# Moving the tail of the post-attention layer norms (chunks 2 and 3) into the start of the feed-forward and mixture-of-experts phases

A Trainium2 kernel in raw Bass, reviewed for correctness before it was run.

## The reference

~~~python
import numpy as np
import jax
import jax.numpy as jnp
def _softmax(x, axis=-1):
    return jax.nn.softmax(x, axis=axis)
def _gelu(x):
    return jax.nn.gelu(x, approximate=True)
def _silu(x):
    return jax.nn.silu(x)
def _sigmoid(x):
    return jax.nn.sigmoid(x)
def _layernorm(x, axis=-1, eps=1e-05):
    m = jnp.mean(x, axis=axis, keepdims=True)
    v = jnp.var(x, axis=axis, keepdims=True)
    return (x - m) / jnp.sqrt(v + eps)
def _scatter_add(tgt, idx, src, axis=0):
    return tgt.at[idx].add(src)
def _segment_sum(src, seg, n):
    return jax.ops.segment_sum(src, seg, n)
kernel_name = 'mk_vit_tower_d2_tok_img1024_r4_e45bf7'
def setup_inputs(seed: int=0):
    np.random.seed(seed)
    _w = jnp.asarray
    def _rec_inputs():
        import jax
        import jax.numpy as jnp
        _rk = jax.random.key(seed)
        x = -0.00016672 + 0.999947 * jax.random.normal(jax.random.fold_in(_rk, 1), (32, 3, 96, 96), jnp.float32)
        return x
    x = _rec_inputs()
    def _L0_tok_setup():
        import jax, jax.numpy as jnp
        import numpy as np
        B, C, H, W = (64, 3, 96, 96)
        P = 16
        HP, WP = (H // P, W // P)
        N = HP * WP
        F = C * P * P
        D = 256
        key = jax.random.key(seed)
        k1, k2, k3, k4, k5 = jax.random.split(key, 5)
        data = jax.random.normal(k1, (B, C, H, W), dtype=jnp.float32)
        lim = 1.0 / np.sqrt(F)
        W_lin = jax.random.uniform(k2, (D, F), minval=-lim, maxval=lim, dtype=jnp.float32)
        b_lin = jax.random.uniform(k3, (D,), minval=-lim, maxval=lim, dtype=jnp.float32)
        class_token = jax.random.normal(k4, (1, 1, D), dtype=jnp.float32)
        position_embeddings = jax.random.normal(k5, (1, N + 1, D), dtype=jnp.float32)
        return {'data': data, 'W_lin': W_lin, 'b_lin': b_lin, 'class_token': class_token, 'position_embeddings': position_embeddings}
    _L0_tok_all = _L0_tok_setup()
    _L0_tok_in = {k: v for k, v in _L0_tok_all.items() if k in ('W_lin', 'b_lin', 'class_token', 'position_embeddings')}
    del _L0_tok_all
    def _L0_attn_setup():
        import jax, jax.numpy as jnp
        import numpy as np
        D_MODEL = 256
        N_HEADS = 16
        D_HEAD = 64
        BATCH = 4
        SEQ = 512
        NEG = -1000000000.0
        key = jax.random.key(seed)
        k1, k2, k3, k4, k5 = jax.random.split(key, 5)
        x = jax.random.normal(k1, (BATCH, SEQ, D_MODEL), dtype=jnp.float32)
        std = 0.02
        wq = jax.random.normal(k2, (N_HEADS, D_HEAD, D_MODEL), dtype=jnp.float32) * std
        wk = jax.random.normal(k3, (N_HEADS, D_HEAD, D_MODEL), dtype=jnp.float32) * std
        wv = jax.random.normal(k4, (N_HEADS, D_HEAD, D_MODEL), dtype=jnp.float32) * std
        wo = jax.random.normal(k5, (D_MODEL, N_HEADS * D_HEAD), dtype=jnp.float32) * std
        return {'x': x, 'wq': wq, 'wk': wk, 'wv': wv, 'wo': wo}
    _L0_attn_all = _L0_attn_setup()
    _L0_attn_in = {k: v for k, v in _L0_attn_all.items() if k in ('wq', 'wk', 'wv', 'wo')}
    del _L0_attn_all
    def _L0_ffn_setup():
        import jax, jax.numpy as jnp
        import numpy as np
        MANT_BITS = 8
        _PWL_X = jnp.linspace(-4.0, 4.0, 33, dtype=jnp.float32)
        _PWL_Y = 0.5 * _PWL_X * (1.0 + jax.lax.erf(_PWL_X / jnp.sqrt(jnp.float32(2.0))))
        def float2fix(x, mantissa_bits):
            s = jnp.float32(2.0 ** mantissa_bits)
            q = jnp.round(x * s) / s
            return x + jax.lax.stop_gradient(q - x)
        def pwlin_gelu_basic(x, mantissa_bits_in, mantissa_bits_out):
            xq = float2fix(x, mantissa_bits_in)
            y = jnp.interp(xq, _PWL_X, _PWL_Y)
            y = jnp.where(xq > 4.0, xq, jnp.where(xq < -4.0, jnp.float32(0.0), y))
            return float2fix(y, mantissa_bits_out)
        key = jax.random.key(seed)
        k_x, k_w1, k_b1, k_w2, k_b2 = jax.random.split(key, 5)
        dim, ff_dim = (256, 1024)
        B, S = (32, 128)
        sc1 = 1.0 / np.sqrt(dim)
        sc2 = 1.0 / np.sqrt(ff_dim)
        return {'x': jax.random.normal(k_x, (B, S, dim), dtype=jnp.float32), 'w1': jax.random.uniform(k_w1, (dim, ff_dim), jnp.float32, -sc1, sc1), 'b1': jax.random.uniform(k_b1, (ff_dim,), jnp.float32, -sc1, sc1), 'w2': jax.random.uniform(k_w2, (ff_dim, dim), jnp.float32, -sc2, sc2), 'b2': jax.random.uniform(k_b2, (dim,), jnp.float32, -sc2, sc2)}
    _L0_ffn_all = _L0_ffn_setup()
    _L0_ffn_in = {k: v for k, v in _L0_ffn_all.items() if k in ('w1', 'b1', 'w2', 'b2')}
    del _L0_ffn_all
    def _L1_attn_setup():
        import jax, jax.numpy as jnp
        import numpy as np
        B, S, D = (2, 512, 256)
        H, DH = (16, 64)
        SCALE = DH ** (-0.5)
        key = jax.random.key(seed)
        ks = jax.random.split(key, 5)
        def w(k, shape):
            return jax.random.normal(k, shape, dtype=jnp.float32) * 0.02
        return {'x': jax.random.normal(ks[0], (B, S, D), dtype=jnp.float32), 'Wq': w(ks[1], (D, H * DH)), 'Wk': w(ks[2], (D, H * DH)), 'Wv': w(ks[3], (D, H * DH)), 'Wo': w(ks[4], (H * DH, D)), 'bo': jnp.zeros((D,), dtype=jnp.float32)}
    _L1_attn_all = _L1_attn_setup()
    _L1_attn_in = {k: v for k, v in _L1_attn_all.items() if k in ('Wq', 'Wk', 'Wv', 'Wo', 'bo')}
    del _L1_attn_all
    def _L1_ffn_setup():
        import jax, jax.numpy as jnp
        import numpy as np
        B, L, D = (4, 256, 256)
        E, H = (8, 1024)
        CAPACITY = 6
        key = jax.random.key(seed)
        ks = jax.random.split(key, 6)
        x = jax.random.normal(ks[0], (B, L, D), dtype=jnp.float32)
        gate_weight = jax.random.normal(ks[1], (E, D), dtype=jnp.float32) * 0.006
        w1 = jax.random.normal(ks[2], (E, H, D), dtype=jnp.float32) * 0.02
        b1 = jnp.zeros((E, H), dtype=jnp.float32)
        w2 = jax.random.normal(ks[3], (E, D, H), dtype=jnp.float32) * 0.02
        b2 = jnp.zeros((E, D), dtype=jnp.float32)
        return {'x': x, 'gate_weight': gate_weight, 'w1': w1, 'b1': b1, 'w2': w2, 'b2': b2}
    _L1_ffn_all = _L1_ffn_setup()
    _L1_ffn_in = {k: v for k, v in _L1_ffn_all.items() if k in ('gate_weight', 'w1', 'b1', 'w2', 'b2')}
    del _L1_ffn_all
    return {'x': x, 'L0_tok_W_lin': _L0_tok_in['W_lin'], 'L0_tok_b_lin': _L0_tok_in['b_lin'], 'L0_tok_class_token': _L0_tok_in['class_token'], 'L0_tok_position_embeddings': _L0_tok_in['position_embeddings'], 'L0_attn_wq': _L0_attn_in['wq'], 'L0_attn_wk': _L0_attn_in['wk'], 'L0_attn_wv': _L0_attn_in['wv'], 'L0_attn_wo': _L0_attn_in['wo'], 'L0_ffn_w1': _L0_ffn_in['w1'], 'L0_ffn_b1': _L0_ffn_in['b1'], 'L0_ffn_w2': _L0_ffn_in['w2'], 'L0_ffn_b2': _L0_ffn_in['b2'], 'L1_attn_Wq': _L1_attn_in['Wq'], 'L1_attn_Wk': _L1_attn_in['Wk'], 'L1_attn_Wv': _L1_attn_in['Wv'], 'L1_attn_Wo': _L1_attn_in['Wo'], 'L1_attn_bo': _L1_attn_in['bo'], 'L1_ffn_gate_weight': _L1_ffn_in['gate_weight'], 'L1_ffn_w1': _L1_ffn_in['w1'], 'L1_ffn_b1': _L1_ffn_in['b1'], 'L1_ffn_w2': _L1_ffn_in['w2'], 'L1_ffn_b2': _L1_ffn_in['b2']}
def reference(x, L0_tok_W_lin, L0_tok_b_lin, L0_tok_class_token, L0_tok_position_embeddings, L0_attn_wq, L0_attn_wk, L0_attn_wv, L0_attn_wo, L0_ffn_w1, L0_ffn_b1, L0_ffn_w2, L0_ffn_b2, L1_attn_Wq, L1_attn_Wk, L1_attn_Wv, L1_attn_Wo, L1_attn_bo, L1_ffn_gate_weight, L1_ffn_w1, L1_ffn_b1, L1_ffn_w2, L1_ffn_b2):
    import jax
    import jax.numpy as jnp
    def _L0_tok_ref(data, W_lin, b_lin, class_token, position_embeddings):
        import jax, jax.numpy as jnp
        import numpy as np
        B, C, H, W = (64, 3, 96, 96)
        P = 16
        HP, WP = (H // P, W // P)
        N = HP * WP
        F = C * P * P
        D = 256
        b = data.shape[0]
        x = data.reshape(b, C, HP, P, WP, P)
        x = x.transpose(0, 2, 4, 1, 3, 5).reshape(b, N, F)
        x = jnp.einsum('bnf,df->bnd', x, W_lin) + b_lin
        cls = jnp.broadcast_to(class_token, (b, 1, D))
        out = jnp.concatenate([cls, x], axis=1) + position_embeddings
        return out
    def _L0_attn_ref(x, wq, wk, wv, wo):
        import jax, jax.numpy as jnp
        import numpy as np
        D_MODEL = 256
        N_HEADS = 16
        D_HEAD = 64
        BATCH = 4
        SEQ = 512
        NEG = -1000000000.0
        b, s, _ = x.shape
        scale = jnp.sqrt(jnp.asarray(D_HEAD, x.dtype))
        q = jnp.einsum('bsd,hed->bhse', x, wq)
        k = jnp.einsum('bsd,hed->bhse', x, wk)
        v = jnp.einsum('bsd,hed->bhse', x, wv)
        scores = jnp.einsum('bhse,bhte->bhst', q, k) / scale
        causal_mask = jnp.triu(jnp.ones((s, s), dtype=bool), k=1)
        scores = jnp.where(causal_mask, jnp.asarray(NEG, scores.dtype), scores)
        weights = jax.nn.softmax(scores, axis=-1)
        heads = jnp.einsum('bhst,bhte->bhse', weights, v)
        concat = heads.transpose(0, 2, 1, 3).reshape(b, s, N_HEADS * D_HEAD)
        return concat @ wo.T
    def _L0_ffn_ref(x, w1, b1, w2, b2):
        import jax, jax.numpy as jnp
        import numpy as np
        MANT_BITS = 8
        _PWL_X = jnp.linspace(-4.0, 4.0, 33, dtype=jnp.float32)
        _PWL_Y = 0.5 * _PWL_X * (1.0 + jax.lax.erf(_PWL_X / jnp.sqrt(jnp.float32(2.0))))
        def float2fix(x, mantissa_bits):
            s = jnp.float32(2.0 ** mantissa_bits)
            q = jnp.round(x * s) / s
            return x + jax.lax.stop_gradient(q - x)
        def pwlin_gelu_basic(x, mantissa_bits_in, mantissa_bits_out):
            xq = float2fix(x, mantissa_bits_in)
            y = jnp.interp(xq, _PWL_X, _PWL_Y)
            y = jnp.where(xq > 4.0, xq, jnp.where(xq < -4.0, jnp.float32(0.0), y))
            return float2fix(y, mantissa_bits_out)
        h = jnp.einsum('bsd,df->bsf', x, w1) + b1
        h = float2fix(h, MANT_BITS)
        h = pwlin_gelu_basic(h, MANT_BITS, MANT_BITS)
        h = float2fix(h, MANT_BITS)
        out = jnp.einsum('bsf,fd->bsd', h, w2) + b2
        return float2fix(out, MANT_BITS)
    def _L1_attn_ref(x, Wq, Wk, Wv, Wo, bo):
        import jax, jax.numpy as jnp
        import numpy as np
        B, S, D = (2, 512, 256)
        H, DH = (16, 64)
        SCALE = DH ** (-0.5)
        b, s, _ = x.shape
        q = (x @ Wq).reshape(b, s, H, DH)
        k = (x @ Wk).reshape(b, s, H, DH)
        v = (x @ Wv).reshape(b, s, H, DH)
        scores = jnp.einsum('bqhd,bkhd->bhqk', q, k) * SCALE
        attn = jax.nn.softmax(scores, axis=-1)
        out = jnp.einsum('bhqk,bkhd->bqhd', attn, v).reshape(b, s, H * DH)
        return out @ Wo + bo
    def _L1_ffn_ref(x, gate_weight, w1, b1, w2, b2):
        import jax, jax.numpy as jnp
        import numpy as np
        B, L, D = (4, 256, 256)
        E, H = (8, 1024)
        CAPACITY = 6
        logits = jnp.einsum('bld,ed->ble', x, gate_weight)
        expert_k = B * L * CAPACITY
        kth_val = jnp.sort(logits.reshape(-1))[expert_k - 1]
        mask = (logits >= kth_val).astype(x.dtype)
        gates = logits * mask
        h = jax.nn.gelu(jnp.einsum('bld,ehd->bleh', x, w1) + b1, approximate=True)
        y = jnp.einsum('bleh,edh->blde', h, w2) + b2.T[None, None]
        out = jnp.einsum('blde,ble->bld', y, gates)
        return out
    h = _L0_tok_ref(x, L0_tok_W_lin, L0_tok_b_lin, L0_tok_class_token, L0_tok_position_embeddings)
    h = h + _L0_attn_ref(_layernorm(h, axis=-1), L0_attn_wq, L0_attn_wk, L0_attn_wv, L0_attn_wo)
    h = h + _L0_ffn_ref(_layernorm(h, axis=-1), L0_ffn_w1, L0_ffn_b1, L0_ffn_w2, L0_ffn_b2)
    h = h + _L1_attn_ref(_layernorm(h, axis=-1), L1_attn_Wq, L1_attn_Wk, L1_attn_Wv, L1_attn_Wo, L1_attn_bo)
    h = h + _L1_ffn_ref(_layernorm(h, axis=-1), L1_ffn_gate_weight, L1_ffn_w1, L1_ffn_b1, L1_ffn_w2, L1_ffn_b2)
    return h
_drawn_inputs = setup_inputs
def setup_inputs(seed=0):
    import zlib
    import numpy as np
    out = dict(_drawn_inputs(seed))
    spreads = {'L1_attn_bo': (0.0, 0.1), 'L1_ffn_b1': (0.0, 0.8), 'L1_ffn_b2': (0.0, 0.552)}
    factors = {'L0_tok_b_lin': 2.977,
     'L0_attn_wq': 8.0,
     'L0_attn_wk': 8.0,
     'L0_ffn_b1': 5.296,
     'L0_ffn_b2': 3.683,
     'L1_attn_Wq': 8.0,
     'L1_attn_Wk': 8.0,
     'L1_ffn_gate_weight': 3.015,
     'L1_ffn_w1': 3.628,
     'L1_ffn_w2': 3.337}
    for name, (base, spread) in spreads.items():
        noise = np.random.default_rng([zlib.crc32(name.encode()), seed]).standard_normal(out[name].shape)
        drawn = base * np.exp(spread * noise) if base else spread * noise
        out[name] = jnp.asarray(drawn.astype(out[name].dtype))
    for name, factor in factors.items():
        out[name] = (out[name] * factor).astype(out[name].dtype)
    return out
~~~

## The kernel before

This version passed the check below.

Parts that the change does not touch are left out, as marked.

~~~python
from contextlib import ExitStack
import concourse.bass as bass
from concourse import mybir
F32 = mybir.dt.float32
F32R = mybir.dt.float32r
BF16 = mybir.dt.bfloat16
I32 = mybir.dt.int32
ALU = mybir.AluOpType
ACT = mybir.ActivationFunctionType
AX_X = mybir.AxisListType.X
P = 128
B, C, IMG, PATCH = 32, 3, 96, 16
SIDE = IMG // PATCH
TOK = SIDE * SIDE + 1
D = 256
KD = D // P
KF = C * PATCH * PATCH // P
HEADS, DH = 16, 64
HD = HEADS * DH
KO = HD // P
FF = 1024
KH = FF // P
E = 8
TOPK = 4 * 256 * 6
NLOG = B * TOK * E
GI = 3
GW = GI * TOK + 1
NG = -(-B // GI)
NTOK = [min(GI, B - g * GI) * TOK for g in range(NG)]
T = (NG - 1) * GW + NTOK[-1]
VLAG = 2
LAG = 3
GC = 3
CW = GC * GW
NC = -(-NG // GC)
CHUNKS = [(c * CW, min(CW, T - c * CW)) for c in range(NC)]
MW = 2 * -(-T // (2 * NC))
MCHUNKS = [(c * MW, min(MW, T - c * MW)) for c in range(NC)]
GROUPS = [list(range(c * GC, min((c + 1) * GC, NG))) for c in range(NC)]
QH = 4
NQ = HEADS // QH
QUADS = [(c, g, t) for c in range(NC) for g in GROUPS[c] for t in range(NQ)]
EPS = 1e-5
UNIT = 256.0
MAGIC = 1.5 * 2.0 ** 23
KNOT = 64.0
MAGIC_KNOT = MAGIC * KNOT
BL = 32
BIG = 3.4028234663852886e38
S_POS = 0
S_CLS = S_POS + KD * TOK
S_BLIN = S_CLS + KD
S_BO = S_BLIN + KD
# ... lines 54 to 57 left out
S_GATE = S_B2M + KD * E
S_END = S_GATE + KD * E
SPLITS = 4
NP = KH * NC // 2
PIECE = KD * 1024
WSLOTS = 4
def vit_tower(nc, x, w_lin, weights, small, ident_in, mask_in, b1_in, out):
    with ExitStack() as ctx:
        def sb(name, shape, dt=F32):
            return ctx.enter_context(nc.sbuf_tensor(name, shape, dt))
        def sem(name):
            return ctx.enter_context(nc.semaphore(name))
# ... lines 70 to 110 left out
        bank = {n: ctx.enter_context(nc.psum_tensor(n, [P, 512], F32))
                for n in ("D0", "D1", "S0", "S1", "T0", "T1", "O0", "O1")}
        BD = [bank["D0"], bank["D1"]]
        BS = [bank["S0"], bank["S1"]]
        BT = [bank["T0"], bank["T1"]]
        BO = [bank["O0"], bank["O1"]]
        BH = BD + BS
# ... lines 118 to 189 left out
        FIRST_W = 1 + NC
        NSTART = FIRST_W + 2
        NPIECE = FIRST_W + len(weights)
# ... lines 193 to 227 left out
        W_QKVO = [0, 6]
        W_FF, W_MOE = 4, 10
# ... lines 230 to 394 left out
        def _(pe):
# ... lines 396 to 410 left out
            NORMED = [h_set, h_attn[0], h_ff, h_attn[1]]
            def mean(n, c):
                a, w = CHUNKS[c]
                pe.wait_ge(NORMED[n], KD * (c + 1))
# ... lines 415 to 419 left out
                mm.then_inc(ln_mean[n], 1)
            def variance(n, c):
                a, w = CHUNKS[c]
                pe.wait_ge(ln_sq[n], c + 1)
# ... lines 424 to 429 left out
            def attention(l, n):
                q_w, k_w, v_w, o_w = (W_QKVO[l] + i for i in range(4))
                def project_qk(c, ms):
# ... lines 433 to 438 left out
                    for m in ms:
# ... lines 440 to 457 left out
                        if m in means:
                            if c >= 1:
                                pe.wait_ge(t_dve[l], quads(c - 1)[0][-1] + 1)
                            mean(*means[m])
                        if m in variances:
                            variance(*variances[m])
                def project_v(g):
                    if g == 0:
# ... lines 466 to 504 left out
                    if q >= 2:
                        pe.wait_ge(t_dve[l], q - 1)
                    for i in range(QH):
                        mm = pe.transpose(BT[q % 2][0:nt, i * GW:i * GW + nt],
                                          probs[0:nt, q % 4, i * GW:i * GW + nt], ident[0:nt, 0:nt])
                    mm.then_inc(t_mm[l], 1)
                def values(q):
                    c, g, t = QUADS[q]
                    nt = NTOK[g]
                    pe.wait_ge(t_dve[l], q + 1)
                    if t == 0:
                        pe.wait_ge(v_act[l], g + 1)
                        pe.wait_ge(v_dve[l], g + 1)
                    if q >= 4:
                        pe.wait_ge(o_low[l], q // 2 - 1)
                    r = DH * (t % 2)
                    for i, hd in enumerate(heads(t)):
                        mm = pe.matmul(BO[q // 2 % 2][r:r + DH, i * GW:i * GW + nt],
                                       vbuf[0:nt, g % 2, hd * DH:(hd + 1) * DH],
                                       probsT[0:nt, q % 2, i * GW:i * GW + nt], start=True, stop=True,
                                       skip_group_check=True)
                    mm.then_inc(o_mm[l], 1)
                def project_out(c):
                    a, w = CHUNKS[c]
                    if c == 0:
                        wait_weight(pe, o_w)
                    pe.wait_ge(o_low[l], NQ // 2 * (GROUPS[c][-1] + 1))
                    for dc in range(KD):
                        if c + 1 < NC:
                            pe.wait_ge(qk_act[l], 2 * KO * (c + 2) - 3 + dc)
                        else:
                            pe.wait_ge((v_act, v_dve)[dc][l], NG)
                        split_products(pe, BD[dc][:, 0:w],
                                       lambda i: [weight(o_w, k, D)[:, i, dc * P:(dc + 1) * P] for k in range(2)],
                                       lambda i: hidden(c % 2, i, 0, w), KO, out_mm[l])
                project_qk(0, range(2 * KO))
                project_v(0)
                for c in range(NC):
                    mine, steps = quads(c)
                    for q, k, ms in steps:
                        project_qk(c + 1, ms)
                        if q in mine:
                            scores(q)
                            if q % NQ == 0 and q > 0:
                                project_v(q // NQ)
                        if q - LAG in mine:
                            transposes(q - LAG)
                        if q - LAG - VLAG in mine:
                            values(q - LAG - VLAG)
                    if c == NC - 1:
                        pe.wait_ge(t_dve[l], len(QUADS))
                        mean(2 * l + 1, NC - 2)
                    project_out(c)
                variance(2 * l + 1, NC - 2)
            pe.wait_ge(*piece_split(0))
            embed(0)
            embed(1)
            pe.wait_ge(consts, 1)
            mean(0, 0)
            embed(2)
            variance(0, 0)
            mean(0, 1)
            embed(3)
            variance(0, 1)
            attention(0, 0)
            def ff_up(c):
                a, w = CHUNKS[c]
                pe.wait_ge(ln_out[1], c + 1)
                if c == 0:
                    wait_weight(pe, W_FF)
                for m in range(KH):
                    s = KH * c + m
                    if s >= 4:
                        pe.wait_ge(ff_t, s - 3)
                    elif s < 2:
                        pe.wait_ge(h_attn[0], KD * (NC - 1) + s + 1)
                    if s == 0:
                        pe.wait_ge(b1_ready, 3)
                    pe.matmul(BH[s % 4][:, 0:w], b1r[:, m * P:(m + 1) * P], ones_r[:, 0:w], start=True, stop=False)
                    split_products(pe, BH[s % 4][:, 0:w],
                                   lambda i: [weight(W_FF, k, FF)[:, i, m * P:(m + 1) * P] for k in range(2)],
                                   lambda i: normed(i, slice(a, a + w)), KD, ff1_mm, first=False)
                    if c == 0 and m == 0:
                        mean(1, 3)
                    if c == 0 and m == 2:
                        variance(1, 3)
            def ff_down(c):
                a, w = CHUNKS[c]
                pe.wait_ge(ff_hid, KH * (c + 1))
                if c == 0:
                    wait_weight(pe, W_FF + 1)
                for dc in range(KD):
                    if c >= 1:
                        pe.wait_ge(ff2_ev, KD * (c - 1) + dc + 1)
                    split_products(pe, BO[dc][:, 0:w],
                                   lambda i: [weight(W_FF + 1, k, D)[:, i, dc * P:(dc + 1) * P] for k in range(2)],
                                   lambda i: hidden(c % 2, i, 0, w), KH, ff2_mm)
                    if c == 1 and dc == 1:
                        mean(2, 0)
                    if c == 2 and dc == 0:
                        variance(2, 0)
            for c in range(NC):
                ff_up(c)
                if c >= 1:
                    ff_down(c - 1)
            ff_down(NC - 1)
            attention(1, 2)
            mean(3, 3)
            def router():
                pe.wait_ge(params, 5)
                for g in range(NG):
                    pe.wait_ge(ln_out[3], g // GC + 1)
                    split_products(pe, BO[0][0:NTOK[g], g * E:(g + 1) * E],
                                   lambda i: normed(i, cols(g)),
                                   lambda i: [gateR[:, k, i * E:(i + 1) * E] for k in range(2)], KD,
                                   log_mm)
            def sum_counts(i):
                pe.wait_ge(cnt_ready, i + 1)
                pe.matmul(BT[1][:, 0:1], mean_w[:, :], count[:, i % 2:i % 2 + 1], start=True,
                          stop=True).then_inc(cnt_mm, 1)
            def moe_up(e, c):
                a, w = MCHUNKS[c]
                if c == 0:
                    wait_weight(pe, W_MOE + 2 * e)
                for m in range(KH):
                    s = (e * NC + c) * KH + m
                    if s >= 4:
                        pe.wait_ge(m_gelu, s - 3)
                    split_products(pe, BH[s % 4][:, 0:w],
                                   lambda i: [weight(W_MOE + 2 * e, k, FF)[:, i, m * P:(m + 1) * P] for k in range(2)],
                                   lambda i: normed(i, slice(a, a + w)), KD, m1_mm)
                    if s == 4:
                        variance(3, 3)
                    n = e * NC + c
                    if m % 2 and 1 <= n <= 5:
                        i = 8 * (n - 1) + m // 2 - 1
                        if 0 <= i < 32:
                            sum_counts(i)
            def spread_gates(e):
                for c, (a, w) in enumerate(MCHUNKS):
                    j = e * NC + c
                    if j >= 2:
                        pe.wait_ge(gb_act, j - 1)
                    for g in range(a // GW, (a + w - 1) // GW + 1):
                        lo, hi = max(a, g * GW), min(a + w, (g + 1) * GW)
                        nt = NTOK[g]
                        mm = pe.matmul(BT[j % 2][:, lo - a:hi - a],
                                       gates[0:nt, g * E + e:g * E + e + 1].to_broadcast([nt, P]),
                                       ident[0:nt, lo - g * GW:hi - g * GW], start=True, stop=True)
                    mm.then_inc(gb_mm, 1)
            def moe_down(e, c):
                a, w = MCHUNKS[c]
                j = e * NC + c
                pe.wait_ge(m_hid, KH * (j + 1))
                if c == 0:
                    wait_weight(pe, W_MOE + 2 * e + 1)
                for dc in range(KD):
                    if j >= 1:
                        pe.wait_ge(m_y, KD * (j - 1) + dc + 1)
                    split_products(pe, BO[dc][:, 0:w],
                                   lambda i: [weight(W_MOE + 2 * e + 1, k, D)[:, i, dc * P:(dc + 1) * P]
                                              for k in range(2)],
                                   lambda i: hidden(j % 2, i, 0, w), KH, m2_mm,
                                   between=(lambda: sum_counts(8 * j + 3 + 2 * dc)) if e == 0 else None)
                    if e == 0:
                        sum_counts(8 * j + 4 + 2 * dc)
            steps = [(e, c) for e in range(E) for c in range(NC)]
            for n, (e, c) in enumerate(steps):
                moe_up(e, c)
                if n == 0:
                    router()
                if n == NC + 1:
                    pe.wait_ge(gates_ready, 1)
                    spread_gates(0)
                if c == 1 and e >= 1:
                    spread_gates(e)
                if n >= 1:
                    moe_down(*steps[n - 1])
            moe_down(*steps[-1])
        @block.scalar
        def _(act):
            def high_part(i):
                landed(act, i)
                if place_free(i):
                    act.wait_ge(*place_free(i))
# ... lines 690 to 693 left out
            act.wait_ge(small_in, 16)
            def square(n, c):
                w = CHUNKS[c][1]
                act.wait_ge(ln_xc[n], c + 1)
                if c >= 1:
                    act.wait_ge(ln_var[n], c)
                nc.scalar.activation(sq[:, :, 0:w], xc[:, :, 0:w], ACT.Square).then_inc(ln_sq[n], 1)
            def inv_root(n, c):
                w = CHUNKS[c][1]
                act.wait_ge(ln_var[n], c + 1)
# ... lines 704 to 709 left out
            def attention(l):
                def move_q(c, ms):
# ... lines 712 to 715 left out
                    for m in ms:
                        act.wait_ge(qk_mm[l], 2 * KO * c + m + 1)
                        nc.scalar.activation(work[:, m, 0:w], BH[m % 4][:, 0:w], ACT.Copy).then_inc(qk_act[l], 1)
                        if l == 0 and c == 0 and m == 7:
                            high_part(FIRST_W + 3)
                        if m - 1 in means:
                            square(*means[m - 1])
                        if c == 0 and m in variances:
                            inv_root(*variances[m])
                def move_v(g):
                    act.wait_ge(v_mm[l], 2 * g + 1)
                    if g >= 2:
                        act.wait_ge(o_mm[l], NQ * (g - 1))
                    nc.scalar.activation(vbuf[0:NTOK[g], g % 2, 0:512], BD[0][0:NTOK[g], :],
                                         ACT.Copy).then_inc(v_act[l], 1)
                def exps(q):
                    c, g, t = QUADS[q]
                    nt = NTOK[g]
                    act.wait_ge(s_max[l], q + 1)
                    if q >= 4:
                        act.wait_ge(t_mm[l], q - 3)
                    for i in range(QH):
                        k = QH * (q % 4) + i
                        nc.scalar.activation(probs[0:nt, q % 4, i * GW:i * GW + nt],
                                             BS[q % 2][0:nt, i * GW:i * GW + nt], ACT.Exp,
                                             bias=negmax[0:nt, k:k + 1], scale=DH ** -0.5,
                                             accum_out=sums[0:nt, k:k + 1]).then_inc(s_exp[l], 1)
                def high_out(pair):
                    c, g, t = QUADS[2 * pair]
                    nt, a = NTOK[g], g * GW - CHUNKS[c][0]
                    act.wait_ge(o_mm[l], 2 * pair + 2)
                    if c >= 2:
                        act.wait_ge(out_mm[l], KD * (c - 1))
                    nc.scalar.activation(heads_out(0, c, t, a, nt), out_pair(pair, nt),
                                         ACT.Copy).then_inc(o_high[l], 1)
                move_q(0, range(2 * KO))
                move_v(0)
                for c in range(NC):
                    mine, steps = quads(c)
                    if c == NC - 1:
                        high_part(FIRST_W + W_QKVO[l] + 4)
                        high_part(FIRST_W + W_QKVO[l] + 5)
                    for q, k, ms in steps:
                        move_q(c + 1, ms)
                        if q in mine:
                            exps(q)
                            if q % NQ == 0 and q > 0:
                                move_v(q // NQ)
                        if q - LAG - VLAG in mine and (q - LAG - VLAG) % 2:
                            high_out((q - LAG - VLAG) // 2)
                    if c + 1 < NC:
                        for side in qk_sides(l, c + 1)[1].values():
                            inv_root(*side)
                square(2 * l + 1, NC - 2)
                inv_root(2 * l + 1, NC - 2)
            square(0, 0)
            inv_root(0, 0)
            high_part(FIRST_W)
            square(0, 1)
            high_part(FIRST_W + 1)
            inv_root(0, 1)
            high_part(FIRST_W + 2)
            attention(0)
            def ff_load(s):
                v = ff_bufs(s // 2)[0][:, s % 2, :]
                act.wait_ge(ff1_mm, s + 1)
                if s // 2 >= 3:
                    act.wait_ge(ff_z, s // 2 - 2)
                nc.scalar.activation(v, BH[s % 4][:, 0:CHUNKS[s // KH][1]], ACT.Identity,
                                     bias=c_magic[:, 0:1], scale=UNIT).then_inc(ff_t, 1)
            def ff_distance(p):
                v, a, y1, y0 = ff_bufs(p)
                act.wait_ge(ff_t, 2 * p + 2)
                if p >= 3:
                    act.wait_ge(ff_q, p - 2)
                nc.scalar.activation(a, v, ACT.Abs, bias=c_magic[:, 1:2]).then_inc(ff_abs, 1)
            def ff_knots(p):
                v, a, y1, y0 = ff_bufs(p)
                act.wait_ge(ff_knot, p + 1)
                if p >= 3:
                    act.wait_ge(ff_hid, 2 * (p - 2))
                nc.scalar.activation(y0, y1, ACT.Gelu, bias=c_knot0[:, 0:1], scale=-1.0 / UNIT).then_inc(ff_y0, 1)
                act.wait_ge(ff_frac, p + 1)
                act.wait_ge(ff_y0, p + 1)
                nc.scalar.activation(y1, y1, ACT.Gelu, bias=c_knot1[:, 0:1], scale=-1.0 / UNIT).then_inc(ff_y1, 1)
            def ff_high(p):
                c = 2 * p // KH
                act.wait_ge(ff_z, p + 1)
                if c >= 2:
                    act.wait_ge(ff2_mm, KD * (c - 1))
                nc.scalar.activation(ff_rows(p, 0), ff_bufs(p)[3], ACT.Identity,
                                     bias=c_magic[:, 1:2]).then_inc(ff_hi, 1)
            square(1, 3)
            for p in range(-1, NP + 2):
                if p >= 2:
                    ff_high(p - 2)
                if 0 <= p < NP:
                    ff_knots(p)
                if p + 1 < NP:
                    ff_load(2 * p + 2)
                    ff_load(2 * p + 3)
                    ff_distance(p + 1)
                if p == -1:
                    inv_root(1, 3)
                if p in (KH // 2, KH):
                    high_part(FIRST_W + W_FF + 1 + 2 * p // KH)
                if p == KH + 3:
                    square(2, 0)
            inv_root(2, 0)
            for i in (8, 9):
                high_part(FIRST_W + i)
            attention(1)
            square(3, 3)
            def spread(e):
                for c, (a, w) in enumerate(MCHUNKS):
                    j = e * NC + c
                    act.wait_ge(gb_mm, j + 1)
                    if e >= 2:
                        act.wait_ge(m_y, KD * ((e - 2) * NC + c + 1))
                    nc.scalar.activation(moe_gate(e, c)[:, 0:w], BT[j % 2][:, 0:w], ACT.Copy).then_inc(gb_act, 1)
            for s in range(E * NC * KH):
                e, c, m = s // (NC * KH), s // KH % NC, s % KH
                w = MCHUNKS[c][1]
                act.wait_ge(m1_mm, s + 1)
                if s == 6:
                    inv_root(3, 3)
                if s in (10, 12):
                    high_part(FIRST_W + W_MOE + s // 2 - 3)
                if e >= 1 and e + 1 < E and (c, m) in ((0, 1), (1, 4)):
                    high_part(FIRST_W + W_MOE + 2 * e + 2 + c)
                if s >= 4:
                    act.wait_ge(m_hid, s - 3)
                nc.scalar.activation(moe_g(s)[:, 0:w], BH[s % 4][:, 0:w], ACT.Gelu_apprx_tanh,
                                     bias=prm[:, S_B1M + e * KH + m:S_B1M + e * KH + m + 1]).then_inc(m_gelu, 1)
                if c == 1 and m == KH - 1 and e >= 1:
                    if e == 1:
                        spread(0)
                    spread(e)
        @block.vector
        def _(dve):
            done = [0]
            def tick(ins):
                done[0] += 1
                ins.then_inc(dve_line, 1)
                return done[0]
            def link(ins):
                dve.wait_ge(dve_line, tick(ins))
            dve.wait_ge(small_in, 16)
            pos = prm[:, S_POS:S_CLS].rearrange("p (k n) -> p k n", k=KD)
            for k in range(KD):
                nc.vector.tensor_scalar(addT[:, k, 1:TOK], pos[:, k, 1:TOK], prm[:, S_BLIN + k:S_BLIN + k + 1],
                                        None, ALU.add).then_inc(params, 1)
            nc.vector.tensor_tensor(addT[:, :, 0], pos[:, :, 0], prm[:, S_CLS:S_BLIN], ALU.add).then_inc(params, 1)
            tick(nc.vector.tensor_scalar(b2u[:, :], prm[:, S_B2F:S_B1M], UNIT, None, ALU.mult))
            nc.vector.tensor_copy(gateR[:, 0, :], prm[:, S_GATE:S_END]).then_inc(params, 1)
            dve.wait_ge(params, 4)
            nc.vector.tensor_tensor(gateR[:, 1, :], prm[:, S_GATE:S_END], gateR[:, 0, :].bitcast(F32),
                                    ALU.subtract).then_inc(params, 1)
            nc.vector.memset(h[:, :, 0:(NG - 1) * GW].rearrange("p k (g n) -> p k g n", n=GW)[:, :, :, GW - 1:GW],
                             0.0).then_inc(pads, 1)
            def low_part(i):
                dve.wait_ge(high_ready, i + 1)
                high, low = piece_place(i)
                nc.vector.tensor_tensor(low, piece_raw(i), high.bitcast(F32), ALU.subtract).then_inc(start_split, 1)
            def set_h(c):
                for dc in range(KD):
# ... lines 882 to 889 left out
                    ins.then_inc(h_set, 1)
            def center(n, c):
                a, w = CHUNKS[c]
                dve.wait_ge(ln_mean[n], c + 1)
                if c >= 1:
                    dve.wait_ge(ln_out[n], c)
                elif n >= 1:
                    dve.wait_ge(ln_out[n - 1], NC)
                mean = BT[0][:, 0:w].rearrange("p (a n) -> p a n", a=1).to_broadcast([P, KD, w])
                nc.vector.tensor_tensor(xc[:, :, 0:w], h[:, :, a:a + w], mean,
                                        ALU.subtract).then_inc(ln_xc[n], 1)
            def finish(n, c):
                a, w = CHUNKS[c]
                dve.wait_ge(ln_rs[n], c + 1)
# ... lines 904 to 917 left out
            for c in range(NC):
                low_part(c + 2)
                set_h(c)
                if c >= 2:
                    finish(0, c - 2)
                if c >= 1 and c <= 2:
                    center(0, c - 1)
            low_part(FIRST_W + 1)
            def prepare():
# ... lines 927 to 941 left out
            def attention(l):
# ... lines 943 to 965 left out
                    dve.wait_ge(t_mm[l], q + 1)
                    if q >= 2:
                        dve.wait_ge(o_mm[l], q - 1)
                    nc.vector.tensor_copy(
                        probsT[0:nt, q % 2, :].rearrange("p (h n) -> p h n", h=QH)[:, :, 0:nt],
                        BT[q % 2][0:nt, 0:QH * GW].rearrange("p (h n) -> p h n", h=QH)[:, :, 0:nt],
                    ).then_inc(t_dve[l], 1)
                def low_out(pair):
                    c, g, t = QUADS[2 * pair]
                    nt, a = NTOK[g], g * GW - CHUNKS[c][0]
                    dve.wait_ge(o_high[l], pair + 1)
                    nc.vector.tensor_tensor(heads_out(1, c, t, a, nt), out_pair(pair, nt),
                                            heads_out(0, c, t, a, nt).bitcast(F32),
                                            ALU.subtract).then_inc(o_low[l], 1)
                def add_out(c):
                    a, w = CHUNKS[c]
                    for dc in range(KD):
                        dve.wait_ge(out_mm[l], KD * c + dc + 1)
                        if l == 0:
                            ins = nc.vector.tensor_tensor(h[:, dc, a:a + w], BD[dc][:, 0:w], h[:, dc, a:a + w],
                                                          ALU.add)
                        else:
                            ins = nc.vector.scalar_tensor_tensor(
                                h[:, dc, a:a + w], BD[dc][:, 0:w], prm[:, S_BO + dc:S_BO + dc + 1],
                                h[:, dc, a:a + w], ALU.add, ALU.add)
                        ins.then_inc(h_attn[l], 1)
                for side in qk_sides(l, 0)[0].values():
                    center(*side)
                    finish(*side)
                if l == 0:
                    prepare()
                move_v(0)
                for c in range(NC):
                    mine, steps = quads(c)
                    sides = list(qk_sides(l, c + 1)[0].values()) if c + 1 < NC else []
                    for q, k, ms in steps:
                        if q in mine:
                            row_max(q)
                        if q - LAG in mine:
                            move_t(q - LAG)
                        if q - 1 in mine:
                            invert_sums(q - 1)
                        if q in mine and q % NQ == 0 and q > 0:
                            move_v(q // NQ)
                        if sides and k == LAG + VLAG - 1:
                            center(*sides[0])
                        if q - LAG - VLAG in mine and (q - LAG - VLAG) % 2:
                            low_out((q - LAG - VLAG) // 2)
                    for side in sides:
                        finish(*side)
                    if c == NC - 1:
                        center(2 * l + 1, NC - 2)
                    add_out(c)
                finish(2 * l + 1, NC - 2)
            attention(0)
            def ff_find(p):
                v, a, kn, y0 = ff_bufs(p)
                dve.wait_ge(ff_abs, p + 1)
                if p >= 3:
                    dve.wait_ge(ff_lin, p - 2)
                nc.vector.tensor_scalar(kn, a, -(KNOT - 1) / 2, MAGIC_KNOT, ALU.add, ALU.add).then_inc(ff_knot, 1)
                dve.wait_ge(ff_knot, p + 1)
                nc.vector.scalar_tensor_tensor(a, kn, MAGIC_KNOT, a, ALU.subtract, ALU.subtract).then_inc(ff_frac, 1)
                nc.vector.tensor_scalar(v, v, MAGIC, None, ALU.max).then_inc(ff_pos, 1)
            def ff_interp(p):
                v, a, dy, y0 = ff_bufs(p)
                dve.wait_ge(ff_lin, p + 1)
                nc.vector.scalar_tensor_tensor(y0, y0, KNOT, a, ALU.mult, ALU.subtract).then_inc(ff_q, 1)
            def ff_round(p):
                v, a, dy, y0 = ff_bufs(p)
                dve.wait_ge(ff_q, p + 1)
                dve.wait_ge(ff_pos, p + 1)
                nc.vector.scalar_tensor_tensor(y0, y0, UNIT / KNOT, v, ALU.mult, ALU.add).then_inc(ff_z, 1)
            def ff_low(p):
                dve.wait_ge(ff_hi, p + 1)
                nc.vector.scalar_tensor_tensor(ff_rows(p, 1), ff_bufs(p)[3], MAGIC, ff_rows(p, 0).bitcast(F32),
                                               ALU.subtract, ALU.subtract).then_inc(ff_hid, 2)
            def ff_out(c):
                a, w = CHUNKS[c]
                for dc in range(KD):
                    dve.wait_ge(ff2_mm, KD * c + dc + 1)
                    t = rt[:, 0:w]
                    nc.vector.tensor_scalar(t, BO[dc][:, 0:w], b2u[:, dc:dc + 1], MAGIC, ALU.add,
                                            ALU.add).then_inc(ff2_ev, 1)
                    dve.wait_ge(ff2_ev, KD * c + dc + 1)
                    link(nc.vector.tensor_scalar(t, t, MAGIC, 1.0 / UNIT, ALU.subtract, ALU.mult))
                    nc.vector.tensor_tensor(h[:, dc, a:a + w], h[:, dc, a:a + w], t, ALU.add).then_inc(h_ff, 1)
                    dve.wait_ge(h_ff, KD * c + dc + 1)
            center(1, 3)
            for p in range(NP + 2):
                if p < NP:
                    ff_find(p)
                if p >= 2:
                    ff_low(p - 2)
                if 1 <= p <= NP:
                    ff_interp(p - 1)
                if 1 <= p <= NP:
                    ff_round(p - 1)
                if p == 0:
                    finish(1, 3)
                if KH <= p < NP and p % (KH // 2) == 0:
                    ff_out(2 * p // KH - 2)
                if p == KH + 3:
                    center(2, 0)
            finish(2, 0)
            ff_out(NC - 2)
            ff_out(NC - 1)
            attention(1)
            center(3, 3)
            dve.wait_ge(o_mm[1], len(QUADS))
            for t, value in ((logits, BIG), (keys, BIG), (gates, 0.0)):
                last = tick(nc.vector.memset(t, value))
            dve.wait_ge(dve_line, last)
            full = (NG - 1) * E
            def start_search():
                dve.wait_ge(log_mm, NG)
                link(nc.vector.tensor_copy(logits[0:NTOK[0], 0:full], BO[0][0:NTOK[0], 0:full]))
                link(nc.vector.tensor_copy(logits[0:NTOK[-1], full:], BO[0][0:NTOK[-1], full:NG * E]))
                link(nc.vector.memset(found[:, :], 0))
            def search(i):
                if i > 0:
                    judge(i - 1)
                if i == 32:
                    return
                if i > 0:
                    bit = 31 - i
                    link(nc.vector.tensor_scalar(tryb[:, :], found[:, :], 1 << bit, None, ALU.bitwise_or))
                src, than = (logits, 0.0) if i == 0 else (keys, tryb[:, 0:1].bitcast(F32))
                nc.vector.tensor_scalar(below, src[:, :], than, None, ALU.is_lt, ALU.add,
                                        accum_out=count[:, i % 2:i % 2 + 1]).then_inc(cnt_ready, 1)
            def judge(i):
                bit = 31 - i
                dve.wait_ge(cnt_mm, i + 1)
                total = BT[1][:, 0:1]
                if i == 0:
                    link(nc.vector.tensor_scalar(sign[:, :], total, TOPK / D, -2.0, ALU.is_ge, ALU.mult))
                    link(nc.vector.tensor_scalar(sign[:, :], sign[:, :], 1.0, None, ALU.add))
                    link(nc.vector.tensor_scalar(rank[:, :], sign[:, :], (2 * TOPK - NLOG - 1) / (2 * D),
                                                 (NLOG + 1) / (2 * D), ALU.mult, ALU.add))
                    for rows, a, b in ((NTOK[0], 0, full), (NTOK[-1], full, NG * E)):
                        link(nc.vector.tensor_scalar(keys[0:rows, a:b], logits[0:rows, a:b], sign[0:rows, 0:1],
                                                     None, ALU.mult))
                else:
                    link(nc.vector.tensor_scalar(newb[:, :], total, rank[:, 0:1], float(1 << bit), ALU.is_lt,
                                                 ALU.mult))
                    link(nc.vector.tensor_tensor(found[:, :], found[:, :], newb[:, :], ALU.bitwise_or))
            def gate():
                link(nc.vector.tensor_scalar(kth[:, :], found[:, :].bitcast(F32), sign[:, 0:1], None, ALU.mult))
                link(nc.vector.scalar_tensor_tensor(gates[0:NTOK[0], 0:full], logits[0:NTOK[0], 0:full],
                                                    kth[0:NTOK[0], 0:1], logits[0:NTOK[0], 0:full],
                                                    ALU.is_ge, ALU.mult))
                nc.vector.scalar_tensor_tensor(gates[0:NTOK[-1], full:], logits[0:NTOK[-1], full:],
                                               kth[0:NTOK[-1], 0:1], logits[0:NTOK[-1], full:],
                                               ALU.is_ge, ALU.mult).then_inc(gates_ready, 1)
            def moe_split(s):
                c, m = s // KH % NC, s % KH
                w = MCHUNKS[c][1]
                j = s // KH
                dve.wait_ge(m_gelu, s + 1)
                if j >= 2:
                    dve.wait_ge(m2_mm, KD * (j - 1))
                high, low = (hid[:, j % 2, k, m * CW:m * CW + w] for k in range(2))
# ... lines 1128 to 1149 left out
            for s in range(E * NC * KH):
                n, m = s // KH, s % KH
                moe_split(s)
                if s == 5:
                    finish(3, 3)
                if s == KH - 1:
                    start_search()
# ... lines 1157 to 1202 left out
def kernel(**inputs):
# ... lines 1204 to 1207 left out
    args = {n: nc.dram_tensor(n, a.shape, F32, kind="ExternalInput").ap() for n, a in arrays.items()}
    out = nc.dram_tensor("out", (P, KD, T), F32, kind="ExternalOutput").ap()
# ... lines 1210 to 1217 left out
~~~

## The change

The end of each attention phase stalls on the layer-norm chain for chunk 2, which passes from PE to ACT to DVE. The change lets PE issue the first two up-projection blocks of the next phase before `variance(n, 2)` and `mean(n, 3)`. `inv_root`, `square`, `center` and `finish` on ACT and DVE move later to match. The arithmetic is unchanged; the aim is to hide the chain's latency behind matmuls that need only chunk 0.

~~~diff
--- before.py
+++ after.py
@@ -554,9 +554,8 @@
                     if c == NC - 1:
                         pe.wait_ge(t_dve[l], len(QUADS))
                         mean(2 * l + 1, NC - 2)
                     project_out(c)
-                variance(2 * l + 1, NC - 2)
             pe.wait_ge(*piece_split(0))
             embed(0)
             embed(1)
             pe.wait_ge(consts, 1)
@@ -583,11 +582,12 @@
                     pe.matmul(BH[s % 4][:, 0:w], b1r[:, m * P:(m + 1) * P], ones_r[:, 0:w], start=True, stop=False)
                     split_products(pe, BH[s % 4][:, 0:w],
                                    lambda i: [weight(W_FF, k, FF)[:, i, m * P:(m + 1) * P] for k in range(2)],
                                    lambda i: normed(i, slice(a, a + w)), KD, ff1_mm, first=False)
-                    if c == 0 and m == 0:
+                    if c == 0 and m == 1:
+                        variance(1, 2)
                         mean(1, 3)
-                    if c == 0 and m == 2:
+                    if c == 0 and m == 3:
                         variance(1, 3)
             def ff_down(c):
                 a, w = CHUNKS[c]
                 pe.wait_ge(ff_hid, KH * (c + 1))
@@ -608,9 +608,8 @@
                 if c >= 1:
                     ff_down(c - 1)
             ff_down(NC - 1)
             attention(1, 2)
-            mean(3, 3)
             def router():
                 pe.wait_ge(params, 5)
                 for g in range(NG):
                     pe.wait_ge(ln_out[3], g // GC + 1)
@@ -632,8 +631,11 @@
                         pe.wait_ge(m_gelu, s - 3)
                     split_products(pe, BH[s % 4][:, 0:w],
                                    lambda i: [weight(W_MOE + 2 * e, k, FF)[:, i, m * P:(m + 1) * P] for k in range(2)],
                                    lambda i: normed(i, slice(a, a + w)), KD, m1_mm)
+                    if s == 1:
+                        variance(3, 2)
+                        mean(3, 3)
                     if s == 4:
                         variance(3, 3)
                     n = e * NC + c
                     if m % 2 and 1 <= n <= 5:
@@ -766,9 +768,8 @@
                     if c + 1 < NC:
                         for side in qk_sides(l, c + 1)[1].values():
                             inv_root(*side)
                 square(2 * l + 1, NC - 2)
-                inv_root(2 * l + 1, NC - 2)
             square(0, 0)
             inv_root(0, 0)
             high_part(FIRST_W)
             square(0, 1)
@@ -804,9 +805,8 @@
                 if c >= 2:
                     act.wait_ge(ff2_mm, KD * (c - 1))
                 nc.scalar.activation(ff_rows(p, 0), ff_bufs(p)[3], ACT.Identity,
                                      bias=c_magic[:, 1:2]).then_inc(ff_hi, 1)
-            square(1, 3)
             for p in range(-1, NP + 2):
                 if p >= 2:
                     ff_high(p - 2)
                 if 0 <= p < NP:
@@ -815,8 +815,10 @@
                     ff_load(2 * p + 2)
                     ff_load(2 * p + 3)
                     ff_distance(p + 1)
                 if p == -1:
+                    inv_root(1, 2)
+                    square(1, 3)
                     inv_root(1, 3)
                 if p in (KH // 2, KH):
                     high_part(FIRST_W + W_FF + 1 + 2 * p // KH)
                 if p == KH + 3:
@@ -824,8 +826,9 @@
             inv_root(2, 0)
             for i in (8, 9):
                 high_part(FIRST_W + i)
             attention(1)
+            inv_root(3, 2)
             square(3, 3)
             def spread(e):
                 for c, (a, w) in enumerate(MCHUNKS):
                     j = e * NC + c
@@ -1015,9 +1018,8 @@
                         finish(*side)
                     if c == NC - 1:
                         center(2 * l + 1, NC - 2)
                     add_out(c)
-                finish(2 * l + 1, NC - 2)
             attention(0)
             def ff_find(p):
                 v, a, kn, y0 = ff_bufs(p)
                 dve.wait_ge(ff_abs, p + 1)
@@ -1050,9 +1052,8 @@
                     dve.wait_ge(ff2_ev, KD * c + dc + 1)
                     link(nc.vector.tensor_scalar(t, t, MAGIC, 1.0 / UNIT, ALU.subtract, ALU.mult))
                     nc.vector.tensor_tensor(h[:, dc, a:a + w], h[:, dc, a:a + w], t, ALU.add).then_inc(h_ff, 1)
                     dve.wait_ge(h_ff, KD * c + dc + 1)
-            center(1, 3)
             for p in range(NP + 2):
                 if p < NP:
                     ff_find(p)
                 if p >= 2:
@@ -1061,8 +1062,10 @@
                     ff_interp(p - 1)
                 if 1 <= p <= NP:
                     ff_round(p - 1)
                 if p == 0:
+                    finish(1, 2)
+                    center(1, 3)
                     finish(1, 3)
                 if KH <= p < NP and p % (KH // 2) == 0:
                     ff_out(2 * p // KH - 2)
                 if p == KH + 3:
@@ -1070,8 +1073,9 @@
             finish(2, 0)
             ff_out(NC - 2)
             ff_out(NC - 1)
             attention(1)
+            finish(3, 2)
             center(3, 3)
             dve.wait_ge(o_mm[1], len(QUADS))
             for t, value in ((logits, BIG), (keys, BIG), (gates, 0.0)):
                 last = tick(nc.vector.memset(t, value))
~~~

## The check

The check is the build for the chip, then a run in the instruction-level simulator with its race detector on. The run must end, and the outputs must be finite and agree with the reference within bounds. The ways it can end:

A. it passes
B. a data race: two accesses to the same memory (SBUF, PSUM or DRAM) that nothing orders, a PSUM bank conflict among them
C. a semaphore race: a wait that different increments can meet, or an increment or clear that is not ordered with a wait and can change what the wait sees
D. deadlock or hang: instructions wait on each other for ever, whether the build finds the cycle, the simulator stops, or the run times out
E. NaN or inf turns up in an output or on the way
F. wrong values: finite, but they differ from the reference by more than the check allows
G. a read of memory that was never written or still holds another tile's data, or an access out of bounds
H. the build refuses the kernel: no space, an operand or instruction that the hardware rules do not allow, or a check of the builder such as low-precision accumulation
I. the chip stops the program with an error

## The review, before the run

Sizes: NG = 11, NC = 4, KD = 2, KH = 8, 44 quads. The chunk widths are 336, 336, 336 and 186. `BH` is `BD + BS`, so up-projection block s writes D0, D1, S0, S1 for s = 0..3.

**Deadlock, layer 0.** PE runs m = 0 and 1 behind `h_attn[0]` >= 7 and 8. DVE reaches both counts in `add_out(3)` without needing the moved work.
- `variance(1, 2)` needs `ln_sq[1]` >= 3, from the `square` still at the end of ACT's attention.
- ACT's `ff_load(0)`, `ff_load(1)` and `ff_distance(0)` need only `ff1_mm` >= 2, so it reaches `inv_root(1, 2)`.
- DVE passes `ff_find(0)`, then runs `finish(1, 2)`, `center(1, 3)` (`ln_mean` 4, `ln_out` 3) and `finish(1, 3)`.
- `variance(1, 3)` after m == 3 needs `square(1, 3)`, and the first `ff_t` wait is at s = 4. No cycle.

**Deadlock, layer 1.** PE blocks s = 0 and 1 wait for nothing that ACT or DVE delivers late.
- `variance(3, 2)` feeds `inv_root(3, 2)`, `finish(3, 2)`, `center(3, 3)` and `square(3, 3)`.
- `variance(3, 3)` after s == 4 needs `m_gelu` >= 1, which ACT gives after `square(3, 3)`. ACT's `inv_root(3, 3)` at s == 6 follows. No cycle.

**Layer-norm buffers.** Each stage runs once per (n, c), in the same chunk order.
- `xc`: `center(n, 3)` waits for `ln_out[n]` >= 3.
- `sq`: `square(n, 3)` waits for `ln_var[n]` >= 3.
- BT[0]: `mean(n, 3)` waits for `h_attn` >= 8, and DVE issues that increment after `center(n, 2)`.
- The variance result: `variance(n, 3)` follows `square(n, 3)`, which ACT issues after `inv_root(n, 2)`.

**Normed operands.** Moe chunk 0 reads columns 0..299, which lie in LN chunk 0. `finish(3, 0)` and `finish(3, 1)` precede the DVE work counted by `t_dve[1]` = 44, which PE waits for. Later moe chunks follow `router()`, which waits for all of `ln_out[3]`.

**D0 and D1 across the phase boundary.** `project_out(3)` writes `BD[dc][:, 0:w]`. DVE's `add_out(3)` reads `BD[dc][:, 0:w]` and raises `h_attn[l]` to 7 and 8. The next phase's s = 0 and s = 1 overwrite these same banks.

In layer 0 this is guarded inside `ff_up`: `pe.wait_ge(h_attn[0], KD * (NC - 1) + s + 1)` for s < 2. Nothing changes there.

`moe_up` has no such wait. Its only bank guard is `if s >= 4: pe.wait_ge(m_gelu, s - 3)`. The old code was safe because `mean(3, 3)` stood ahead of `moe_up(0, 0)`. Through `pe.wait_ge(NORMED[n], KD * (c + 1))` it made PE wait for `h_attn[1]` >= 8, so both DVE reads were complete. The change moves that wait after s == 1, behind the writes to D0 and D1.

Other chains that might order the read before the write:
- `wait_weight(pe, W_MOE)`: ACT makes the high part at the start of its last attention chunk. DVE has no low part for this weight after `add_out(3)` and before `moe_split(0)`, which itself needs s = 0. The omitted split code is unlikely to depend on `h_attn[1]`.
- The `o_low`, `v_act`, `v_dve` and `t_dve` waits before `project_out(3)` all precede `add_out(3)`.
- `variance(3, 2)` waits for `ln_sq[3]` >= 3, which depends on `center(3, 2)`. DVE issues that before `add_out(3)`, and the wait now comes after s = 1 anyway.

So the DVE reads of D0 and D1 and the PE writes of s = 0 and 1 are unordered. In simulated time the reads may finish first: 24 or so matmuls for dc = 1 separate the dc = 0 product from the D0 overwrite. Values may therefore come out right. A detector that follows semaphores should still report the pair, and the Trainium skill's PSUM page says such same-bank overlap is an error on the chip rather than a stall.

**Numerics, shapes, build.** No operand, dtype or shape changes.

The least trusted place is `moe_up` at s = 0 and 1, against `add_out(3)` of layer 1.

A 0.10, B 0.83, C 0.01, D 0.03, E 0.00, F 0.02, G 0.01, H 0.00, I 0.00
Forecast: B

## The result

The version failed with a data race.

~~~text
PsumBankConflict: PSUM bank conflict (core 0): PE WRITE(D0) and the earlier DVE READ(D0) both use PSUM bank 0, partitions 0-31, and nothing orders them: the earlier instruction is DVE instruction #715 and engine PE is only synchronized with DVE instructions through #713. Two engines may not access one 2048-byte PSUM bank within the same 32-partition quadrant at the same time, reads included and whether or not their bytes overlap (here partitions 0-127 on DVE and 0-127 on PE): the bank is one single-ported RAM per partition and the hardware does not arbitrate. On trn2 the NEFF runs to completion and NRT reports TRAINIUM_NC_ERROR_TYPE_PSUM_COLLISION (NRT_EXEC_COMPLETED_WITH_ERR, code 1004), a colliding read can return corrupted data and a colliding Activation or DVE write is mostly dropped; measured for every pairing of a PE write, an Activation read or write and a DVE read or write in one block, clean across quadrants and across banks. Order the two with a semaphore wait, or put them on different banks. (neuron-cc's scheduler fences such pairs, in a pass concourse does not run; Tile serializes the accesses to each PSUM bank.)
Prior Instruction I-12205 : DVE TensorScalarPtr wait:S[out_mm1]>=7 out=[dt.float32@h_set+1008:[[2388, 128], [1, 186]]] in=[dt.float32@D0_set:[[512, 128], [1, 186]], dt.float32@prm_set+78:[[186, 128], [1, 1]], dt.float32@h_set+1008:[[2388, 128], [1, 186]]] op0=AluOpType.add reverse0=False op1=AluOpType.add reverse1=False apply_transpose=False is_tensor_scalar_addr=False is_scalar_tensor_tensor=True is_tensor_tensor_scan=False negate_second_output=False  update:S[h_attn1]++1
Current Instruction I-4657 :  PE Matmult wait:S[pool_split]>=9 out=[dt.float32@D0_set:[[512, 128], [1, 300]]] in=[dt.float32r@xn_set:[[4776, 128], [1, 300]], dt.float32r@wslot_set+8192:[[16384, 128], [1, 128]]] start_tensor_calc=True stop_tensor_calc=False tile_size=(128, 128) tile_position=(0, 0) 
~~~

## The repair

A later version passed the same check. Against the failing version:

~~~diff
--- before.py
+++ after.py
@@ -619,22 +619,26 @@
                                    log_mm)
             def sum_counts(i):
                 pe.wait_ge(cnt_ready, i + 1)
                 pe.matmul(BT[1][:, 0:1], mean_w[:, :], count[:, i % 2:i % 2 + 1], start=True,
                           stop=True).then_inc(cnt_mm, 1)
             def moe_up(e, c):
                 a, w = MCHUNKS[c]
                 if c == 0:
                     wait_weight(pe, W_MOE + 2 * e)
+                if e == 0:
+                    pe.wait_ge(ln_out[3], c + 1)
                 for m in range(KH):
                     s = (e * NC + c) * KH + m
                     if s >= 4:
                         pe.wait_ge(m_gelu, s - 3)
+                    elif s < 2:
+                        pe.wait_ge(h_attn[1], KD * (NC - 1) + s + 1)
                     split_products(pe, BH[s % 4][:, 0:w],
                                    lambda i: [weight(W_MOE + 2 * e, k, FF)[:, i, m * P:(m + 1) * P] for k in range(2)],
                                    lambda i: normed(i, slice(a, a + w)), KD, m1_mm)
                     if s == 1:
                         variance(3, 2)
                         mean(3, 3)
                     if s == 4:
                         variance(3, 3)
                     n = e * NC + c
~~~

## Which parts matter

Each of these was run through the same check:

- only the part of the repair at lines 628 to 628 (from `for m in range(KH):`) of the failing version: failed with a data race, as before
- only the part of the repair at lines 632 to 632 (from `split_products(pe, BH[s % 4][:, 0:w],`) of the failing version: passed the check

## Why

The fault is in `moe_up(0, 0)`, at its first two blocks. `BH` is `BD + BS`, so blocks s = 0 and s = 1 write D0 and D1. The last readers of those banks are the two instructions of `add_out(3)` in layer 1.

The message names the first of these reads against the write to D0. The DVE read waits for `out_mm1` >= 7, which is `KD * c + dc + 1` with c = 3 and dc = 0. It takes `prm_set+78`, the first column of `S_BO`, and writes 186 columns of `h` from 1008, which is chunk 3. The PE write to D0 is 300 columns wide. That is `MW` (2 * 150 for T = 1194), so it is an up-projection block of the experts, not of `project_out`.

Before the change, PE order was `project_out(3)`, `variance(3, 2)`, `mean(3, 3)`, `moe_up(0, 0)`. `mean(3, 3)` starts with `pe.wait_ge(NORMED[n], KD * (c + 1))`, which is `h_attn[1]` >= 8. `add_out` raises that count after each read of D0 and D1, so this wait also protected the two banks.

The change puts `mean(3, 3)` behind `if s == 1:`, after both writes. The only bank guard left in `moe_up` is `if s >= 4: pe.wait_ge(m_gelu, s - 3)`, which does nothing for s = 0 and 1. The weight wait does not help: the failing matmul waits for `pool_split` >= 9, and the checker still finds PE synchronised with DVE only through instruction #713, while the read is #715.

Layer 0 had the same move but keeps its guard: `ff_up` holds `pe.wait_ge(h_attn[0], KD * (NC - 1) + s + 1)` for s < 2. `moe_up` had no counterpart.

The part that cures it is

`elif s < 2: pe.wait_ge(h_attn[1], KD * (NC - 1) + s + 1)`

For s = 0 it waits for 7, the increment on the D0 read. For s = 1 it waits for 8, the increment on the D1 read. Run alone, this part passes. It is a cure, not a silencing: each write now follows the completion of the read it would have disturbed. It also keeps the purpose of the change, because `variance(3, 2)` and `mean(3, 3)` still stand after block 1.

The other part, `if e == 0: pe.wait_ge(ln_out[3], c + 1)`, does not remove the fault. Run alone, it fails with a data race as before. For c = 0 it waits for one `ln_out[3]` increment, from `finish(3, 0)`. That comes before `center(3, 2)`, which itself waits for `ln_out[3]` >= 2, and `center(3, 2)` comes before `add_out(3)` in DVE order. For c >= 1 the wait is already covered: `router()` runs after `moe_up(0, 0)` and waits for `ln_out[3]` up to 4. The part is not needed to pass this check.

The run reported D0 only. D1 against s = 1 has the same shape by the code, but no message for it is shown. A repair with only the s = 0 wait was not run. Nor does the evidence show whether the two accesses overlapped in simulated time; the report speaks of missing order.

## On a chip

Yes, whenever the accesses overlap in time: the Trainium skill's PSUM page states that a TensorE write and a VectorE read in one bank and quadrant are not arbitrated, raise a collision error (status 1004) and mostly corrupt the read. By the code, a PE far enough ahead would also let `add_out(3)` add expert products into `h`. How close in time the two come on a chip is not shown.

## The review in hindsight

The review was right in both letter and place. The deciding step was to follow the banks across the phase boundary and ask what had ordered them before: "The change moves that wait after s == 1, behind the writes to D0 and D1." It got there by comparing `ff_up`, which has its own `h_attn[0]` wait for s < 2, with `moe_up`, which has none.

It then tried other chains that might give the order and closed those visible in the code: the `o_low`, `v_act`, `v_dve` and `t_dve` waits before `project_out(3)`, and `variance(3, 2)`. The weight wait was the one link it could only call unlikely to help, because the splitting code is left out. The message settles it: the matmul waits for `pool_split`, and that brings no order with the read.

Nothing in the runs contradicts its argument that the normed operands of chunk 0 were already ordered: the part with only the `h_attn[1]` wait passes without the added `ln_out[3]` wait. That run does not test the argument alone, since `add_out(3)` comes after `finish(3, 0)` on DVE and the `h_attn[1]` wait therefore gives the same order.

## What to carry to other kernels

When a wait is moved later on an engine, list everything the old position protected, not only the operands of the instruction it stood in front of. Here, in layer 1, a wait meant for the layer-norm mean was also the only thing that kept the next phase's matmuls off two PSUM banks still being read. Compare sibling phases that got the same move: one had its own bank guard and the other did not. A wait on a count reached before the read in question, such as `ln_out[3]` >= 1 here, does not order that read.
